# A change to a kernel

A Trainium2 kernel in raw Bass. Each change is traced through the code before it is run; then its result is given, and at the end why.

## The inputs

The reference program's inputs, by name, type and shape:

~~~text
x: float32 [4, 512, 512]
ctx_1024: float32 [4, 512, 256]
L0_attn_wq: float32 [512, 512]
L0_attn_wk: float32 [64, 512]
L0_attn_wv: float32 [64, 512]
L0_attn_wo: float32 [512, 512]
L0_attn_bq: float32 [512]
L0_attn_bk: float32 [64]
L0_attn_bv: float32 [64]
L0_xattn_in_proj_w: float32 [512, 256]
L0_xattn_conv_w: float32 [512, 1, 4]
L0_xattn_conv_b: float32 [512]
L0_xattn_x_proj_w: float32 [48, 512]
L0_xattn_dt_proj_w: float32 [512, 16]
L0_xattn_dt_proj_b: float32 [512]
L0_xattn_A_log: float32 [512, 16]
L0_xattn_D: float32 [512]
L0_ffn_Wg: float32 [1408, 512]
L0_ffn_Wu: float32 [1408, 512]
L0_ffn_Wd: float32 [512, 1408]
L0_ffn_Wr: float32 [8, 512]
L0_ffn_Ag: float32 [8, 16, 512]
L0_ffn_Bg: float32 [8, 1408, 16]
L0_ffn_Au: float32 [8, 16, 512]
L0_ffn_Bu: float32 [8, 1408, 16]
L0_ffn_Ad: float32 [8, 16, 1408]
L0_ffn_Bd: float32 [8, 512, 16]
~~~

## The kernel

This version passes the check below. Parts that the changes do not touch are left out, as marked.

~~~python
from contextlib import ExitStack
import concourse.bass as bass
from concourse import mybir
F32 = mybir.dt.float32
BF16 = mybir.dt.bfloat16
ALU = mybir.AluOpType
ACT = mybir.ActivationFunctionType
AX = mybir.AxisListType
P = 128
BATCH, L, D = 4, 512, 512
HEADS, KV_HEADS, HD = 16, 2, 32
NT = L // P
KT = D // P
MT = HEADS * HD // P
HPT = P // HD
# ... lines 16 to 22 left out
DFF = 1408
FT = DFF // P
NE, LR = 8, 16
EPS = 1e-5
SCALE = HD ** -0.5
# ... lines 28 to 35 left out
VD = KV_HEADS * HD
# ... lines 37 to 40 left out
    return [float(c) for c in fit.convert(kind=np.polynomial.Polynomial).coef]
POLY = log1p_coefficients(9)
NPOLY = len(POLY)
EVAL = [(0, 0)]
for _f in range(FT):
    EVAL += [(_f, 1)] + [(_f + 1, 0)] * (_f + 1 < FT) + [(_f, 2)]
EVAL_AT = {fk: e for e, fk in enumerate(EVAL)}
EVALS = len(EVAL)
STEPS = MT * NT * 2
# ... lines 50 to 67 stand in the diff
        pieces += [("mul", n), ("run", n), ("out", n)]
    assert sum(counts) == len(pieces), (sum(counts), len(pieces))
    slots, at, k = [{"dve": [], "bc": [], "decay": [], "add": []} for _ in range(SLOTS)], {}, 0
    for s, count in enumerate(counts):
        for piece in pieces[k:k + count]:
            slots[s]["dve"].append(piece)
            at[piece] = s
        k += count
    for n in range(NS):
        slots[between(at["poly", NPOLY - 4] if n < 2 else at["out", n - 2], at["mul", n])]["bc"].append(n)
        slots[between(at["poly", NPOLY + 1] if n < 2 else at["run", n - 2], at["run", n])]["decay"].append(n)
        slots[at["out", n]]["add"].append(n)
    return slots
# ... lines 81 to 83 left out
IN_EVALS = [(0, 2, 1)[k] if e >= POLY_AT and f <= LAST_TILE else 0 for e, (f, k) in enumerate(EVAL)]
IN_DOWN = 22
FREE_DOWN = 1
LAST_STEPS = 1
IN_DOWN_FIRST = 13
PLAN_FIRST = plan([0] * DOWN + spread_over(IN_DOWN_FIRST, FT) +
                  spread_over(PIECES - IN_DOWN_FIRST, STEPS - LAST_STEPS) + [0] * LAST_STEPS)
PLAN_NEXT = plan(IN_EVALS + spread_over(IN_DOWN, FT - FREE_DOWN) + [0] * FREE_DOWN +
                 spread_over(PIECES - sum(IN_EVALS) - IN_DOWN, STEPS - LAST_STEPS) + [0] * LAST_STEPS)
def projections(f):
    raw = f - 1 if 1 <= f <= MT + KV_HEADS else None
    back = f - 2 if 2 <= f <= MT + KV_HEADS + 1 else None
    return raw, back, {MT + KV_HEADS + 2: 0, MT + KV_HEADS + 3: 1}.get(f)
def broadcasts(slots, s):
    return [("bc", 2 * n + c) for n in slots[s]["bc"] for c in range(2)]
# ... lines 99 to 107 stand in the diff
        names += [("xin", j) for j in range(JT)] + [("dt", j) for j in range(JT)]
    else:
        if not last:
            names += [("xin", j) for j in range(XIN_EARLY)]
        names += [("yt", i) for i in range(NT)]
        if not last:
            names += [("xin", j) for j in range(XIN_EARLY, JT)]
        names += [("xt2", i) for i in range(NT)] + [("mask", k) for k in range(4)] + [("lowg", 0), ("lowu", 0)]
# ... lines 116 to 135 stand in the diff
def decoder_layer(nc, x, ctx_t, wq, wk, wv, wo, w_in, w_x, w_dt, w_lora, w_r, b_down, a_down, w_tiles, w_adapt, w_down,
                  vectors, constants, out):
    with ExitStack() as stack:
        def sb(name, shape, dt=F32):
            return stack.enter_context(nc.sbuf_tensor(name, shape, dt))
        def ps(name, shape):
            return stack.enter_context(nc.psum_tensor(name, shape, F32))
        def sem(name):
            return stack.enter_context(nc.semaphore(name))
        wq_sb = sb("wq_sb", [P, KT, HEADS * HD])
        wk_sb = sb("wk_sb", [P, KV_HEADS, KT, P])
        wv_sb = sb("wv_sb", [P, KT, P])
        wo_sb = sb("wo_sb", [P, MT, D])
# ... lines 149 to 154 left out
        ad_sb = sb("ad_sb", [P, FT, P])
# ... lines 156 to 167 left out
        xt = sb("xt", [P, KT, L])
        r1 = sb("r1", [P, 12, L])
        probs, xn, hb = r1[:, 0:4, :], r1[:, 8:12, :], r1[:, 0:FT, :]
        probs_t = [r1[:, 4 + k, :] for k in range(4)] + [xt[:, k, :] for k in range(4)]
        attn_t, down_low = xn, r1[:, FT, :]
        xn_att = sb("xn_att", [P, NT, D])
        r2 = sb("r2", [P, 15, L])
        keys, q_t, q_raw, rope_tmp = r2[:, 0:8, :], r2[:, 8:12, :], r2[:, 12:14, :], r2[:, 14, :]
# ... lines 176 to 179 left out
        v_sb = sb("v_sb", [P, NT, KV_HEADS * HD])
# ... lines 181 to 192 left out
        split_f = sb("split_f", [P, L])
# ... lines 194 to 205 left out
        row_inv = sb("row_inv", [P, 4, HPT])
# ... lines 207 to 216 left out
        loaded = {k: sem("loaded_" + k) for k in ("vec", "const", "in", "att", "mamba", "ffn", "ctx", "x")}
# ... lines 218 to 221 left out
        consts_ready = sem("consts_ready")
        conv_halved = sem("conv_halved")
        work_full = [sem("work_full0"), sem("work_full1")]
        work_free = [sem("work_free0"), sem("work_free1")]
        norm_chain = {k: sem("norm_chain_" + k) for k in ("att", "z", "ffn")}
        rstd_ready = {k: sem("rstd_ready_" + k) for k in ("att", "z", "ffn")}
        xn_ready = {k: sem("xn_ready_" + k) for k in ("att", "z", "ffn")}
        xt_ready = {k: sem("xt_ready_" + k) for k in ("att", "ffn")}
        q_raw_ready = sem("q_raw_ready")
# ... lines 231 to 236 stand in the diff
        v_ready = sem("v_ready")
        scores_ready = sem("scores_ready")
        max_chain = sem("max_chain")
        bias_ready = sem("bias_ready")
        exp_done = sem("exp_done")
        inv_chain = sem("inv_chain")
        pt_full = sem("pt_full")
        pt_ready = sem("pt_ready")
        pv_done = sem("pv_done")
# ... lines 246 to 285 left out
        class Count:
# ... lines 287 to 294 left out
            def end(self):
                assert self.n == self.per, (self.semaphore, self.n, self.per)
# ... lines 297 to 319 left out
        def _(sp):
            def load_ctx(b):
                if not first_batch(b):
                    sp.wait_ge(qk_ready, b * (MT + KV_HEADS))
# ... lines 324 to 328 left out
            def load_w(t, f):
                if f >= 2:
                    sp.wait_ge(gu_ready, t * EVALS + EVAL_AT[f - 2, 0] + 1)
                else:
                    sp.wait_ge(scores_ready, t * STEPS + 1)
                sp.dma_start(w_sb[:, f % 2, :], w_tiles[f]).then_inc(w_loaded[f % 2], 16)
            def load_wb(t, f):
                if f >= 2:
                    sp.wait_ge(gu_ready, t * EVALS + EVAL_AT[f - 2, 2] + 1)
                sp.dma_start(wb_sb[:, f % 2, :], w_adapt[f]).then_inc(wb_loaded[f % 2], 16)
            def load_wd(t, f):
                if f >= 2:
                    sp.wait_ge(wd_used, t * FT + f - 1)
                else:
                    sp.wait_ge(scores_ready, t * STEPS + 1)
                sp.dma_start(wd_sb[:, f % 2, :], w_down[f]).then_inc(wd_loaded[f % 2], 16)
            def ffn_loads(t):
                for f in range(2, FT):
                    load_w(t, f)
                    load_wb(t, f)
                for f in range(FT):
# ... lines 350 to 356 left out
            sp.dma_start(wk_sb[:], wk).then_inc(loaded["att"], 16)
            sp.dma_start(wv_sb[:], wv).then_inc(loaded["att"], 16)
            sp.dma_start(wo_sb[:], wo).then_inc(loaded["att"], 16)
# ... lines 360 to 376 left out
        def _(pool):
# ... lines 378 to 382 left out
            def add_states(b, slot):
                for n in slot["add"]:
# ... lines 385 to 389 left out
                    nc.gpsimd.tensor_tensor(y_sb[:], y_sb[:], state[:, n % 2, :, :], ALU.add).then_inc(y_added, 1)
            def clear_keys(b):
# ... lines 392 to 394 left out
                nc.gpsimd.memset(keys, 0.0).then_inc(keys_zero, 1)
            def attention(b, slots):
                for s in range(STEPS):
                    add_states(b, slots[ATT + s])
                inverse_deviation("z", b)
            pool.wait_ge(loaded["const"], 16)
            inverse_deviation("att", 0)
            clear_keys(0)
            for f in range(FT):
                add_states(0, PLAN_FIRST[DOWN + f])
            attention(0, PLAN_FIRST)
            with pool.Fori(0, BATCH - 1) as t:
                inverse_deviation("ffn", t)
                for e in range(EVALS):
                    inverse_deviation("att", t + 1, [i for i in range(NT) if NORM_SLOTS[i] == e])
                    add_states(t + 1, PLAN_NEXT[e])
                clear_keys(t + 1)
                for f in range(FT):
                    add_states(t + 1, PLAN_NEXT[DOWN + f])
                attention(t + 1, PLAN_NEXT)
            inverse_deviation("ffn", BATCH - 1)
        @block.scalar
        def _(act):
            def to_sbuf(dst, src, name, b, ffn=False):
                bank = use(name, b, ffn)[0]
                return nc.scalar.activation(dst, src, ACT.Copy).then_inc(work_free[bank], 1)
            def conv_tap(b, tiles):
                for j in tiles:
                    bank = filled(act, ("xin", j), b)
                    nc.scalar.activation(xin_sb[:, j, :], ps_w[:, bank, :], ACT.Copy).then_inc(tap_ready, 1)
# ... lines 425 to 431 left out
            def split_first(b):
                act.wait_ge(xdbl_full, b + 1)
                nc.scalar.activation(xdt_sb[:], ps_b[:, 1, :], ACT.Copy).then_inc(xdt_ready, 1)
# ... lines 435 to 438 left out
            def softplus_parts(b, tiles):
# ... lines 440 to 449 left out
                if JT - 1 in tiles:
                    act.wait_ge(softplus_chain, (b + 1) * 2 * JT)
                    nc.scalar.activation(scrap_a[:], vec[0:1, 0:1], ACT.Copy).then_inc(softplus_in, 1)
            def scan_inputs(b, slot):
                move_bc(b, slot)
                make_decay(b, slot)
            def move_bc(b, slot):
                for n in slot["bc"]:
                    for c in range(2):
                        if n >= 2:
                            act.wait_ge(scan_chain, b * 3 * NS + 3 * (n - 2) + (1 if c == 0 else 3))
                        elif not first_batch(b):
                            act.wait_ge(scan_chain, b * 3 * NS)
                        bank = filled(act, ("bc", 2 * n + c), b)
                        nc.scalar.activation(bc_sb[:, n % 2, c, :], ps_w[:, bank, :], ACT.Copy)\
                            .then_inc(work_free[bank], 1)
            def make_decay(b, slot):
                for n in slot["decay"]:
                    if n == 0:
                        act.wait_ge(dt_ready, b + 1)
                    if n >= 2:
                        act.wait_ge(scan_chain, b * 3 * NS + 3 * (n - 2) + 2)
                    for j in range(JT):
                        nc.scalar.activation(decay[:, n % 2, j, 1:L], dt_sb[:, j, 1:L], ACT.Exp,
                                             scale=decay_rate[:, j, n:n + 1]).then_inc(decay_ready, 1)
            def transposed(kind, name, b, ffn):
                for i in range(NT):
                    bank = filled(act, (name, i), b, ffn)
                    nc.scalar.activation(xt[:, :, i * P:(i + 1) * P],
# ... lines 479 to 486 stand in the diff
                    if n >= 2:
                        act.wait_ge(qk_ready, b * (MT + KV_HEADS) + n - 1)
                    elif not first_batch(b):
# ... lines 490 to 495 stand in the diff
                    nc.scalar.activation(q_raw[:, 0, :], ps_b[:, 0, :], ACT.Identity,
                                         bias=vec[:, V_BV:V_BV + 1]).then_inc(v_moved, 1)
            def attention(b, slots):
                def exponents(s):
                    i = (s // 2) % NT
                    act.wait_ge(bias_ready, b * STEPS + s + 1)
                    if s >= 2:
                        act.wait_ge(inv_chain, b * STEPS + s - 1)
                    for k in range(2):
                        if s >= 2:
                            act.wait_ge(pt_full, b * 2 * STEPS + 2 * (s - 2) + k + 1)
# ... lines 507 to 510 left out
                def move_transposed(s):
                    i = (s // 2) % NT
                    for k in range(2):
                        act.wait_ge(pt_full, b * 2 * STEPS + 2 * s + k + 1)
                        if s >= 4:
                            act.wait_ge(pv_done, b * (STEPS // 2) + s // 2 - 1)
                        nc.scalar.activation(probs_t[(2 * s + k) % 8][:, 0:(i + 1) * P],
                                             ps_b[:, k, 0:(i + 1) * P], ACT.Copy).then_inc(pt_ready, 1)
                def move_output(g):
                    m, i = g // NT, g % NT
                    bank = filled(act, ("pv", g), b)
                    nc.scalar.activation(attn_t[:, m, i * P:(i + 1) * P], ps_w[:, bank, P:2 * P], ACT.Copy)\
                        .then_inc(inv_moved, 1)
                for s in range(STEPS + 4):
                    if 2 <= s < STEPS + 2:
                        move_transposed(s - 2)
                    if s < STEPS:
                        move_bc(b, slots[ATT + s])
                        exponents(s)
                    for g in value_groups(s):
# ... lines 531 to 539 stand in the diff
                nc.scalar.activation(silu_z[i], hz[:, i, :], ACT.Tanh, scale=0.5).then_inc(tanh_z, 1)
            def ffn_masks(t):
                act.wait_ge(router_shift, t + 1)
                nc.scalar.activation(rt[:, 1, :, :], rt[:, 0, :, :], ACT.Exp).then_inc(router_exp, 1)
                for k in range(4):
                    bank = filled(act, ("mask", k), t, True)
                    nc.scalar.activation(mask_t[:, k, :], ps_w[:, bank, :], ACT.Copy).then_inc(work_free[bank], 1)
            def evaluate(t, e):
                f, k = EVAL[e]
# ... lines 549 to 557 left out
            act.dma_start(wq_sb[:], wq).then_inc(loaded["att"], 16)
            act.wait_ge(loaded["vec"], 16)
            nc.scalar.activation(decay_rate[:], vec[:, V_AL:V_AL + JT * NS].rearrange("p (j n) -> p j n", n=NS),
                                 ACT.Exp).then_inc(consts_ready, 1)
            act.wait_ge(conv_halved, 1)
            conv_tap(0, range(JT))
            act.wait_ge(loaded["const"], 16)
            nc.scalar.activation(ident_b[:], ident, ACT.Copy).then_inc(consts_ready, 1)
            nc.scalar.activation(mask_b[:], cst[:, C_MASK:C_MASK + P], ACT.Copy).then_inc(consts_ready, 1)
            nc.scalar.activation(sel_b[:], cst[:, C_SEL:C_SEL + 2 * NS], ACT.Copy).then_inc(consts_ready, 1)
            conv_gate(0)
# ... lines 569 to 576 stand in the diff
                transposed("ffn", "xt2", t, True)
                ffn_masks(t)
                evaluate(t, 0)
                conv_gate(t + 1)
                split_first(t + 1)
                for e in range(EVALS):
                    if e > 0:
                        evaluate(t, e)
# ... lines 585 to 592 stand in the diff
            for e in range(EVALS):
                evaluate(BATCH - 1, e)
        @block.tensor
        def _(pe):
            def project_in(b, tiles):
                pe.wait_ge(loaded["ctx"], 16 * b + 16)
                for j in tiles:
                    bank = fill(pe, ("xin", j), b)
                    for k in range(CT):
# ... lines 602 to 617 left out
            def broadcast_bc(b, slot):
                for n in slot["bc"]:
                    if n == 0:
                        pe.wait_ge(bc_stack_ready, b + 1)
                    for c in range(2):
                        bank = fill(pe, ("bc", 2 * n + c), b)
                        pick = sel_b[:, NS * c + n:NS * c + n + 1].to_broadcast([P, P])
                        nc.tensor.matmul(ps_w[:, bank, :], pick, bc_stack[:], start=True, stop=True)\
                            .then_inc(work_full[bank], 1)
            def transpose_normed(kind, name, b, ffn):
                src = xn if ffn else xn_att
                for i in range(NT):
                    pe.wait_ge(xn_ready[kind], b * NT + i + 1)
                    bank = fill(pe, (name, i), b, ffn)
                    for k in range(KT):
                        mm = nc.tensor.transpose(ps_w[:, bank, k * P:(k + 1) * P], src[:, i, k * P:(k + 1) * P], ident)
                    mm.then_inc(work_full[bank], 1)
            def xt_moved(name, b, ffn):
                for i in (NT - 2, NT - 1):
# ... lines 637 to 644 stand in the diff
                        xt_moved("xt", b, False)
                    bank = fill(pe, ("raw", raw), b)
                    for k in range(KT):
                        w = wq_sb[:, k, raw * P:(raw + 1) * P] if raw < MT else wk_sb[:, raw - MT, k, :]
                        mm = nc.tensor.matmul(ps_w[:, bank, :], w, xt[:, k, :], start=(k == 0), stop=(k == KT - 1))
                    mm.then_inc(work_full[bank], 1)
                if back is not None:
                    bank = fill(pe, ("back", back), b)
                    raw_bank, raw_count = use(("raw", back), b)
# ... lines 654 to 656 left out
                if values == 0:
                    if not first_batch(b):
                        pe.wait_ge(down_ready, b)
                    for k in range(KT):
                        mm = nc.tensor.matmul(ps_b[:, 0, :], wv_sb[:, k, :], xt[:, k, :],
                                              start=(k == 0), stop=(k == KT - 1))
                    mm.then_inc(v_full, 1)
                if values == 1:
                    pe.wait_ge(v_moved, b + 1)
                    for i in range(NT):
                        mm = nc.tensor.transpose(ps_b[:, 0, i * P:(i + 1) * P], q_raw[:, 0, i * P:(i + 1) * P], ident)
# ... lines 668 to 673 stand in the diff
                    if s >= 2:
                        pe.wait_ge(exp_done, b * 2 * STEPS + 2 * (s - 2) + 2)
                    elif not first_batch(b):
                        pe.wait_ge(x3_ready, b * NT - 2 + 2 * s)
                    width = (i + 1) * P
                    first_key = (m * KV_HEADS // MT) * HPT + 2 * pair
                    if 2 * width <= L:
                        both = ps_a[:, 2 * (s % 2), 0:2 * width].rearrange("p (k l) -> p k l", k=2)
                        nc.tensor.matmul(both, q_t[:, m, i * P:(i + 1) * P], keys[:, first_key:first_key + 2, 0:width],
# ... lines 683 to 685 left out
                    else:
                        for k in range(2):
                            nc.tensor.matmul(score_place(s, k), q_t[:, m, i * P:(i + 1) * P],
                                             keys[:, first_key + k, 0:width], start=True, stop=False)
# ... lines 690 to 692 left out
                def transpose_probs(s):
                    i = (s // 2) % NT
                    for k in range(2):
                        pe.wait_ge(exp_done, b * 2 * STEPS + 2 * s + k + 1)
                        if s >= 1:
                            pe.wait_ge(pt_ready, b * 2 * STEPS + 2 * (s - 1) + k + 1)
# ... lines 699 to 702 left out
                def weigh_values(g):
                    m, i = g // NT, g % NT
                    bank = fill(pe, ("pv", g), b)
                    pe.wait_ge(pt_ready, b * 2 * STEPS + 4 * g + 4)
                    kv = m * KV_HEADS // MT
                    pe.wait_ge(inv_chain, b * STEPS + 2 * g + 2)
                    for j in range(HPT):
                        nc.tensor.matmul(ps_w[j * HD:(j + 1) * HD, bank, P:2 * P],
                                         row_inv[:, g % 4, j:j + 1].to_broadcast([P, HD]), ident,
                                         start=True, stop=True, tile_position=(0, j * HD))
                    for kt in range(i + 1):
                        for j in range(HPT):
                            mm = nc.tensor.matmul(ps_w[j * HD:(j + 1) * HD, bank, 0:P],
                                                  v_sb[:, kt, kv * HD:(kv + 1) * HD],
                                                  probs_t[4 * (g % 2) + j][:, kt * P:(kt + 1) * P],
                                                  start=(kt == 0), stop=(kt == i), tile_position=(0, j * HD))
                    mm.then_inc(work_full[bank], 1)
                    nc.tensor.nop().then_inc(pv_done, 1)
                for s in range(STEPS + 4):
                    if s < STEPS:
                        scores(s)
                    if 2 <= s < STEPS + 2:
                        transpose_probs(s - 2)
                    if s < STEPS:
                        broadcast_bc(b, slots[ATT + s])
                    for g in value_groups(s):
# ... lines 729 to 735 stand in the diff
                pe.wait_ge(work_free[pv_bank], pv_count + 1)
                for m in range(MT):
                    mm = nc.tensor.matmul(ps_w[:, bank, :], attn_t[:, m, i * P:(i + 1) * P], wo_sb[:, m, :],
                                          start=(m == 0), stop=(m == MT - 1))
                mm.then_inc(work_full[bank], 1)
            def transpose_gated(t):
                pe.wait_ge(gated_ready, t * JT + JT)
                for i in range(NT):
                    bank = fill(pe, ("yt", i), t, True)
# ... lines 745 to 747 left out
            def base(t, f):
                slot = f % 2
                of_slot = (FT - slot + 1) // 2
                pe.wait_ge(w_loaded[slot], 16 * (t * of_slot + f // 2 + 1))
                if f >= 2:
                    pe.wait_ge(h_ready, t * EVALS + EVAL_AT[f - 2, 2] + 1)
                for half, at in ((0, WG), (1, WU)):
                    for k in range(KT):
                        mm = nc.tensor.matmul(ps_a[:, 2 * (f % 2) + half, :],
                                              w_sb[:, slot, at + k * P:at + (k + 1) * P], xt[:, k, :],
                                              start=(k == 0), stop=False, skip_group_check=True)
                mm.then_inc(gu_ready, 1)
            def add_slot(t, f, k):
                if k == 1:
                    of_slot = (FT - f % 2 + 1) // 2
                    pe.wait_ge(wb_loaded[f % 2], 16 * (t * of_slot + f // 2 + 1))
                pe.wait_ge(h_ready, t * EVALS + EVAL_AT[f, k - 1] + 1)
# ... lines 765 to 769 left out
            def down_adapters(t, f):
                pe.wait_ge(h_ready, t * EVALS + EVAL_AT[f, 2] + 1)
                for k in (1, 2):
                    mm = nc.tensor.matmul(ps_b[:, k - 1, :], ad_sb[:, f, :], hk[:, (2 * f + k - 1) % 4, :],
                                          start=(f == 0), stop=(f == FT - 1), skip_group_check=True)
                mm.then_inc(d_done, 1)
            def ffn_head(t):
                transpose_normed("ffn", "xt2", t, True)
                for i in range(NT):
                    bank, count = use(("xt2", i), t, True)
                    pe.wait_ge(work_free[bank], count + 1)
                    for k in range(KT):
                        mm = nc.tensor.matmul(ps_b[:, 0, i * NE:(i + 1) * NE], xt[:, k, i * P:(i + 1) * P],
# ... lines 783 to 785 left out
            def ffn_masks(t):
# ... lines 787 to 793 left out
                for half, name in ((0, "lowg"), (1, "lowu")):
                    bank = fill(pe, (name, 0), t, True)
                    for k in range(KT):
                        mm = nc.tensor.matmul(ps_w[:, bank, :], lora_sb[:, half, k, :], xt[:, k, :],
                                              start=(k == 0), stop=(k == KT - 1))
                    mm.then_inc(work_full[bank], 1)
            def ffn_tiles(t, b, slots):
                pe.wait_ge(low_ready, 4 * t + 4)
                if b is not None:
                    pe.wait_ge(xdt_ready, b + 1)
                def beside(e):
                    if b is not None:
                        broadcast_bc(b, slots[e])
                        project_dt(b, [j for _, j in dt_uses(e)])
                beside(0)
                for f in range(FT):
                    add_slot(t, f, 1)
                    beside(EVAL_AT[f, 1])
# ... lines 812 to 823 stand in the diff
                        mm = nc.tensor.matmul(ps_a[:, i, :], hb[:, f, i * P:(i + 1) * P], wd_sb[:, f % 2, :],
                                              start=(f == 0), stop=False, skip_group_check=True)
# ... lines 826 to 832 stand in the diff
                                     start=False, stop=True, skip_group_check=True).then_inc(out_full, 1)
            pe.wait_ge(loaded["in"], 16)
            project_in(0, range(JT))
            pe.wait_ge(loaded["mamba"], 32)
            project_x(0)
# ... lines 838 to 846 stand in the diff
                project_in(t + 1, range(XIN_EARLY))
                transpose_gated(t)
                project_in(t + 1, range(XIN_EARLY, JT))
                ffn_head(t)
                ffn_masks(t)
                project_x(t + 1)
                ffn_tiles(t, t + 1, PLAN_NEXT)
                attention(t + 1, PLAN_NEXT)
            transpose_gated(BATCH - 1)
# ... lines 856 to 859 left out
        def _(dve):
            tt, ts, stt = nc.vector.tensor_tensor, nc.vector.tensor_scalar, nc.vector.scalar_tensor_tensor
            def deviation(kind, b, src, i):
# ... lines 863 to 868 left out
                ts(var_eps[:, i:i + 1], mv[:, i, 1:2], EPS, None, ALU.add).then_inc(norm_chain[kind], 1)
# ... lines 870 to 878 left out
            def convolve(b, tiles):
                for j in tiles:
# ... lines 881 to 883 left out
                    for back in range(1, TAPS):
                        tap = conv_half[:, TAPS * j + TAPS - 1 - back:TAPS * j + TAPS - back]
                        stt(conv_sb[:, j, back:L], xin_sb[:, j, 0:L - back], tap, conv_sb[:, j, back:L],
                            ALU.mult, ALU.add).then_inc(conv_chain, 1)
                        dve.wait_ge(conv_chain, (b * JT + j) * 3 + back)
            def activate(b):
                for j in range(JT):
                    dve.wait_ge(conv_tanh, b * JT + j + 1)
                    stt(u_sb[:, j, :], exp_v[:, j, :], 1.0, conv_sb[:, j, :], ALU.add, ALU.mult).then_inc(u_ready, 1)
            def split_bc(b):
# ... lines 894 to 897 left out
                chain.link(dve, tt(split_f[64:128, :], xdt_sb[64:128, :], split_b[64:128, :], ALU.subtract))
                nc.vector.tensor_copy(bc_stack[64:96, :], split_f[64:96, :])
                chain.link(dve, nc.vector.tensor_copy(split_b[96:128, :], split_f[96:128, :]))
                tt(bc_stack[96:128, :], split_f[96:128, :], split_b[96:128, :], ALU.subtract).then_inc(bc_stack_ready, 1)
                chain.end()
            def scan_piece(b, piece):
                kind, n = piece
                if kind == "poly":
# ... lines 906 to 908 left out
                    elif n < NPOLY:
                        dve.wait_ge(poly_chain, b * (NPOLY + 2) + n)
                        stt(du_sb[:].rearrange("p j l -> p (j l)"), du_sb[:].rearrange("p j l -> p (j l)"),
                            POLY[NPOLY - 1 - n], exp_v.rearrange("p j l -> p (j l)"), ALU.add, ALU.mult)\
                            .then_inc(poly_chain, 1)
                    elif n == NPOLY:
                        dve.wait_ge(poly_chain, b * (NPOLY + 2) + n)
                        tt(dt_sb[:], du_sb[:], relu_v, ALU.add).then_inc(poly_chain, 1)
                    else:
                        dve.wait_ge(poly_chain, b * (NPOLY + 2) + n)
                        tt(du_sb[:], dt_sb[:], u_sb, ALU.mult).then_inc(poly_chain, 1)
# ... lines 920 to 923 left out
                if kind == "mul":
# ... lines 925 to 932 left out
                    tt(state[:, n % 2, :, :], du_sb[:], row, ALU.mult).then_inc(scan_chain, 1)
                elif kind == "run":
# ... lines 935 to 937 left out
                    nc.vector.tensor_tensor_scan(flat, decay[:, n % 2, :, :].rearrange("p j l -> p (j l)"), flat, 0.0,
                                                 ALU.mult, ALU.add).then_inc(scan_chain, 1)
                else:
                    bank, count = use(("bc", 2 * n + 1), b)
                    dve.wait_ge(work_free[bank], count + 1)
                    dve.wait_ge(scan_chain, base + 2)
                    row = bc_sb[:, n % 2, 1, :].unsqueeze(1).to_broadcast([P, JT, L])
                    tt(state[:, n % 2, :, :], state[:, n % 2, :, :], row, ALU.mult).then_inc(scan_chain, 1)
            def rotate(b, f):
                total = MT + KV_HEADS
                _, n, values = projections(f)
                if n is not None:
                    raw_bank, raw_count = use(("raw", n), b)
# ... lines 951 to 970 stand in the diff
                    nc.vector.tensor_copy(v_sb[:], ps_b[:, 0, :].rearrange("p (i d) -> p i d", i=NT)[:, :, 0:VD])\
                        .then_inc(v_ready, 1)
            def attention(b, slots):
                def maxima(s):
                    i = (s // 2) % NT
                    dve.wait_ge(scores_ready, b * STEPS + s + 1)
                    width = (i + 1) * P
                    both = (ps_a[:, 2 * (s % 2), 0:2 * width].rearrange("p (k l) -> p k l", k=2) if 2 * width <= L
                            else ps_a[:, 2 * (s % 2):2 * (s % 2) + 2, 0:width])
                    nc.vector.tensor_reduce(neg_max[:, s % 2, :], both, AX.X, ALU.max).then_inc(max_chain, 1)
                    dve.wait_ge(max_chain, b * STEPS + s + 1)
                    ts(bias_max[:, s % 2, :], neg_max[:, s % 2, :], -SCALE, None, ALU.mult).then_inc(bias_ready, 1)
                def invert_sums(s):
                    dve.wait_ge(exp_done, b * 2 * STEPS + 2 * s + 2)
                    nc.vector.reciprocal(row_inv[:, (s // 2) % 4, 2 * (s % 2):2 * (s % 2) + 2], row_sum[:, s % 2, :])\
                        .then_inc(inv_chain, 1)
                def divide(g):
                    m, i = g // NT, g % NT
                    bank = use(("pv", g), b)[0]
                    dve.wait_ge(inv_moved, b * MT * NT + g + 1)
                    place = attn_t[:, m, i * P:(i + 1) * P]
                    tt(place, ps_w[:, bank, 0:P], place, ALU.mult).then_inc(work_free[bank], 1)
                def gate_stages(i):
                    if i < NT:
                        first_sum(b, i)
                        deviation("z", b, xa, i)
                    if 1 <= i < NT + 1:
# ... lines 998 to 1004 stand in the diff
                        invert_sums(s - 1)
                    if s < STEPS:
# ... lines 1007 to 1015 stand in the diff
                if not first_batch(b):
                    dve.wait_ge(stored, b * 16 * NT)
            def first_sum(b, i):
                bank = filled(dve, ("op", i), b)
                tt(xa[:, i, :], ps_w[:, bank, :], xa[:, i, :], ALU.add).then_inc(work_free[bank], 1)
                bank, count = use(("op", i), b)
                dve.wait_ge(work_free[bank], count + 1)
            def gate_y(b, j):
                dve.wait_ge(tanh_z, b * NT + j + 1)
                stt(silu_z[j], silu_z[j], 1.0, hz[:, j, :], ALU.add, ALU.mult).then_inc(z_chain, 1)
# ... lines 1026 to 1029 left out
            def second_sum(t):
                for i in range(NT + 1):
                    if i < NT:
                        bank, count = use(("yt", i), t, True)
                        dve.wait_ge(work_full[bank], count + 1)
                        tt(xb[:, i, :], ps_w[:, bank, :], xa[:, i, :], ALU.add).then_inc(work_free[bank], 1)
# ... lines 1036 to 1040 left out
            def route(t):
# ... lines 1042 to 1052 left out
                tt(logits, raw, spread(rs[:, 0, :]), ALU.subtract).then_inc(router_shift, 1)
                dve.wait_ge(router_exp, t + 1)
                then(nc.vector.tensor_reduce(rs[:, 1, :], prob, AX.X, ALU.add))
                then(nc.vector.reciprocal(rs[:, 2, :], rs[:, 1, :]))
                then(tt(prob, prob, spread(rs[:, 2, :]), ALU.mult))
                def pick(source, weight, winner):
                    then(nc.vector.tensor_reduce(weight, source, AX.X, ALU.max))
                    then(tt(rank, source, spread(weight), ALU.is_equal))
                    then(tt(rank, rank, cand, ALU.mult))
                    then(nc.vector.tensor_reduce(rs[:, 5, :], rank, AX.X, ALU.max))
                    then(tt(winner, rank, spread(rs[:, 5, :]), ALU.is_equal))
                pick(prob, rs[:, 3, :], onehot)
                then(stt(tmp, onehot, -2.0, prob, ALU.mult, ALU.add))
                pick(tmp, rs[:, 4, :], second)
                then(tt(rt[:, 6], second, onehot, ALU.subtract))
                then(tt(rt[:, 7], onehot, spread(rs[:, 3, :]), ALU.mult))
                then(tt(rt[:, 5], second, spread(rs[:, 4, :]), ALU.mult))
# ... lines 1070 to 1074 left out
            def mask_low(t):
# ... lines 1076 to 1078 left out
                for half, name in ((0, "lowg"), (1, "lowu")):
                    bank = filled(dve, (name, 0), t, True)
                    tt(low[:, 2 * half, :], ps_w[:, bank, :], mask_t[:, 0, :], ALU.mult).then_inc(low_ready, 1)
                    tt(low[:, 2 * half + 1, :], ps_w[:, bank, :], mask_t[:, 1, :], ALU.mult).then_inc(low_ready, 1)
                    dve.wait_ge(low_ready, 4 * t + 2 * half + 2)
                    nc.vector.tensor_copy(scrap[:], ps_w[0:1, bank, 0:1]).then_inc(work_free[bank], 1)
            def evaluate(t, e):
# ... lines 1086 to 1088 left out
                stt(gate[:, e % 2, :], gate[:, e % 2, :], 1.0, ps_a[:, bank, :], ALU.add, ALU.mult)\
                    .then_inc(gate_chain, 1)
                if k > 0 and f >= 2:
                    dve.wait_ge(d_done, t * FT + f - 1)
                dst = hb[:, f, :] if k == 0 else hk[:, (2 * f + k - 1) % 4, :]
                dve.wait_ge(gate_chain, t * EVALS + e + 1)
                tt(dst, gate[:, e % 2, :], ps_a[:, bank + 1, :], ALU.mult).then_inc(h_ready, 1)
            def weigh_down(t):
                dve.wait_ge(d_done, t * FT + FT)
                chain = Count(down_chain, 2, t)
                chain.inc(tt(mask_t[:, 2, :], ps_b[:, 0, :], mask_t[:, 2, :], ALU.mult))
                chain.link(dve, tt(mask_t[:, 3, :], ps_b[:, 1, :], mask_t[:, 3, :], ALU.mult))
                tt(down_low, mask_t[:, 2, :], mask_t[:, 3, :], ALU.add).then_inc(down_ready, 1)
                chain.end()
            def finish(t):
                for i in range(NT):
                    dve.wait_ge(out_full, t * NT + i + 1)
                    stt(xb[:, i, :], ps_a[:, i, :], 0.5, xb[:, i, :], ALU.mult, ALU.add).then_inc(x3_ready, 1)
# ... lines 1107 to 1116 left out
            normalize("att", 0, xa, xn_att)
            split_bc(0)
            for f in range(FT):
                rotate(0, f)
                for piece in PLAN_FIRST[DOWN + f]["dve"]:
                    scan_piece(0, piece)
            attention(0, PLAN_FIRST)
            with dve.Fori(0, BATCH - 1) as t:
# ... lines 1125 to 1131 left out
                for e in range(1, EVALS):
# ... lines 1133 to 1135 left out
                    if e in NORM_SLOTS:
                        dve.wait_ge(loaded["x"], 16 * t + 32)
                        deviation("att", t + 1, xa, NORM_SLOTS.index(e))
                    for piece in PLAN_NEXT[e]["dve"]:
                        scan_piece(t + 1, piece)
                    if e in NORM_SLOTS:
                        scaled("att", t + 1, xa, xn_att, NORM_SLOTS.index(e))
                weigh_down(t)
                for f in range(FT):
                    rotate(t + 1, f)
                    for piece in PLAN_NEXT[DOWN + f]["dve"]:
                        scan_piece(t + 1, piece)
                finish(t)
                attention(t + 1, PLAN_NEXT)
# ... lines 1150 to 1156 left out
def constant_table():
# ... lines 1158 to 1161 left out
    half = HD // 2
    for m in range(P):
        if m % HD < half:
# ... lines 1165 to 1177 left out
def kernel(**inputs):
# ... lines 1179 to 1182 left out
    def rows(w):
# ... lines 1184 to 1186 left out
    wk4 = [rows(np.tile(a["L0_attn_wk"][g * HD:(g + 1) * HD].T, (1, HPT))) for g in range(KV_HEADS)]
    xw = a["L0_xattn_x_proj_w"].T
    bc = xw[:, RANK:]
    w_x = rows(np.concatenate([xw[:, :RANK], np.zeros((DI, 16), np.float32), bc, bc, bc], axis=1))
    w_dt = np.zeros((P, DI), np.float32)
    w_dt[:RANK] = a["L0_xattn_dt_proj_w"].T
    def adapters(w):
        return rows(w.reshape(NE * LR, D).T)
    wg, wu = rows(a["L0_ffn_Wg"].T), rows(a["L0_ffn_Wu"].T)
# ... lines 1196 to 1199 left out
    for f in range(FT):
        cols = slice(f * P, (f + 1) * P)
        tiles.append(np.concatenate([wg[:, :, cols].reshape(P, -1), wu[:, :, cols].reshape(P, -1)], axis=1))
        tile_adapters.append(np.concatenate([bg[:, cols], bu[:, cols]], axis=1))
    vectors = np.concatenate([
# ... lines 1205 to 1208 left out
        np.stack([np.tile(a["L0_attn_bk"][g * HD:(g + 1) * HD], HPT) for g in range(KV_HEADS)], axis=1),
        np.tile(a["L0_attn_bv"], P // VD)[:, None],
    ], axis=1)
    arrays = {
        "x": a["x"],
        "ctx_t": a["ctx_1024"].transpose(0, 2, 1),
        "wq": rows(a["L0_attn_wq"].T),
        "wk": np.stack(wk4, axis=1),
        "wv": rows(np.tile(a["L0_attn_wv"].T, (1, P // VD))),
        "wo": rows(a["L0_attn_wo"].T),
        "w_in": rows(a["L0_xattn_in_proj_w"].T),
# ... lines 1220 to 1222 left out
        "w_r": rows(a["L0_ffn_Wr"].T),
        "b_down": a["L0_ffn_Bd"].transpose(0, 2, 1).reshape(NE * LR, D),
        "a_down": rows(ad),
        "w_tiles": np.stack(tiles),
        "w_adapt": np.stack(tile_adapters),
        "w_down": a["L0_ffn_Wd"].T.reshape(FT, P, D),
# ... lines 1229 to 1239 left out
~~~

## The check

Each version is built for the chip and then run in the instruction-level simulator with its race detector on. The run must end, and the outputs must be finite and agree with the reference within bounds. A version can fail by a data race, a semaphore race, a deadlock, NaN or inf, wrong values, a read of memory that it has not written, or a refusal by the build. The simulator fills memory that was never written with NaN and refuses most reads of bytes that still belong to an earlier tile.

## Change 1, to the kernel above

~~~diff
--- before.py
+++ after.py
@@ -50,18 +50,19 @@
 DOWN = EVALS
 ATT = DOWN + FT
 SLOTS = ATT + STEPS
-NORM_SLOTS = [EVAL_AT[FT - NT + i, 2] for i in range(NT)]
+NORM_SLOTS = [EVAL_AT[FT - 1 - NT + i, 2] for i in range(NT)]
 DT_SLOTS = (2, 3)
 POLY_AT = 4
 LAST_TILE = FT - 1
 PV_AT = 5
-OUT_AT = STEPS - 2
+OUT_AT = (STEPS - 1, STEPS + 1, STEPS + 2, STEPS + 3)
 XIN_EARLY = JT - 1
 def between(free, used):
     for s in range(free + 1, used):
         if s >= EVALS or EVAL[s][1] == 1:
             return s
-    return max(free, min(free + 1, used - 1))
+    assert used > free
+    return min(free + 1, used)
 def plan(counts):
     pieces = [("poly", k) for k in range(NPOLY + 2)]
     for n in range(NS):
@@ -99,9 +100,11 @@
 def dt_uses(e):
     return [("dt", j) for j in range(JT) if DT_SLOTS[j * len(DT_SLOTS) // JT] == e]
 def out_tiles(s):
-    return [(s - OUT_AT) // 2] if s >= OUT_AT and (s - OUT_AT) % 2 == 0 else []
+    return [OUT_AT.index(s)] if s in OUT_AT else []
 def value_groups(s):
-    return [(s - PV_AT) // 2] if s >= PV_AT and (s - PV_AT) % 2 == 0 else []
+    if s == PV_AT + STEPS - 3:
+        return [STEPS // 2 - 1]
+    return [(s - PV_AT) // 2] if PV_AT <= s < PV_AT + STEPS - 3 and (s - PV_AT) % 2 == 0 else []
 def uses_of(first, last):
     names = []
     if first:
@@ -116,20 +119,20 @@
         if not last:
             for e in range(EVALS):
                 names += broadcasts(PLAN_NEXT, e) + dt_uses(e)
+            names += [("xt", i) for i in range(NT)]
     if not last:
         slots = PLAN_FIRST if first else PLAN_NEXT
         for f in range(FT):
-            if f == 0:
+            if f == 0 and first:
                 names += [("xt", i) for i in range(NT)]
             raw, back, _ = projections(f)
+            names += broadcasts(slots, DOWN + f)
             names += [("raw", raw)] * (raw is not None) + [("back", back)] * (back is not None)
-            names += broadcasts(slots, DOWN + f)
         for s in range(STEPS + 4):
             if s < STEPS:
                 names += broadcasts(slots, ATT + s)
             names += [("pv", g) for g in value_groups(s)]
             names += [("op", i) for i in out_tiles(s)]
-        names += [("op", NT - 1)]
     return {name: k for k, name in enumerate(names)}
 USES_FIRST, USES_NEXT, USES_LAST = uses_of(True, False), uses_of(False, False), uses_of(False, True)
 assert len(USES_FIRST) % 2 == 0 and len(USES_NEXT) % 2 == 0
@@ -231,6 +234,7 @@
         rope_chain = sem("rope_chain")
         qk_ready = sem("qk_ready")
         keys_zero = sem("keys_zero")
+        keys_ready = sem("keys_ready")
         v_full = sem("v_full")
         v_moved = sem("v_moved")
         v_turned = sem("v_turned")
@@ -479,8 +483,6 @@
                                          ps_w[:, bank, :].rearrange("p (k l) -> p k l", k=KT), ACT.Copy)\
                         .then_inc(work_free[bank], 1)
             def project(b, f):
-                if f == 0:
-                    transposed("att", "xt", b, False)
                 n = projections(f)[0]
                 if n is not None:
                     bank = filled(act, ("raw", n), b)
@@ -490,6 +492,15 @@
                         act.wait_ge(down_ready, b)
                     nc.scalar.activation(q_raw[:, n % 2, :], ps_w[:, bank, :], ACT.Identity,
                                          bias=vec[:, V_BQ + n:V_BQ + n + 1]).then_inc(work_free[bank], 1)
+                n = projections(f - 1)[1]
+                if n is not None and n >= MT:
+                    act.wait_ge(qk_ready, b * (MT + KV_HEADS) + n + 1)
+                    if n == MT:
+                        act.wait_ge(keys_zero, b + 1)
+                    for j in range(HPT):
+                        rows = slice(j * HD, (j + 1) * HD)
+                        op = nc.scalar.activation(keys[rows, (n - MT) * HPT + j, :], split_f[rows, :], ACT.Copy)
+                    op.then_inc(keys_ready, 1)
                 if projections(f)[2] == 0:
                     act.wait_ge(v_full, b + 1)
                     act.wait_ge(qk_ready, (b + 1) * (MT + KV_HEADS))
@@ -531,9 +542,7 @@
                         move_output(g)
                     if s < STEPS:
                         make_decay(b, slots[ATT + s])
-                    for i in out_tiles(s - 4):
-                        gate_z(b, i)
-                for i in range(1, NT):
+                for i in range(NT):
                     gate_z(b, i)
             def gate_z(b, i):
                 act.wait_ge(xn_ready["z"], b * NT + i + 1)
@@ -569,8 +578,11 @@
             split_first(0)
             softplus_parts(0, range(JT))
             for f in range(FT):
+                if f == 0:
+                    transposed("att", "xt", 0, False)
+                move_bc(0, PLAN_FIRST[DOWN + f])
                 project(0, f)
-                scan_inputs(0, PLAN_FIRST[DOWN + f])
+                make_decay(0, PLAN_FIRST[DOWN + f])
             attention(0, PLAN_FIRST)
             with act.Fori(0, BATCH - 1) as t:
                 conv_tap(t + 1, range(JT))
@@ -585,8 +597,11 @@
                     scan_inputs(t + 1, PLAN_NEXT[e])
                     softplus_parts(t + 1, [j for _, j in dt_uses(e)])
                 for f in range(FT):
+                    if f == 0:
+                        transposed("att", "xt", t + 1, False)
+                    move_bc(t + 1, PLAN_NEXT[DOWN + f])
                     project(t + 1, f)
-                    scan_inputs(t + 1, PLAN_NEXT[DOWN + f])
+                    make_decay(t + 1, PLAN_NEXT[DOWN + f])
                 attention(t + 1, PLAN_NEXT)
             transposed("ffn", "xt2", BATCH - 1, True)
             ffn_masks(BATCH - 1)
@@ -637,8 +652,6 @@
                     bank, count = use((name, i), b, ffn)
                     pe.wait_ge(work_free[bank], count + 1)
             def project(b, f):
-                if f == 0:
-                    transpose_normed("att", "xt", b, False)
                 raw, back, values = projections(f)
                 if raw is not None:
                     if raw == 0:
@@ -668,6 +681,7 @@
                     mm.then_inc(v_turned, 1)
             def attention(b, slots):
                 pe.wait_ge(qk_ready, (b + 1) * (MT + KV_HEADS))
+                pe.wait_ge(keys_ready, (b + 1) * KV_HEADS)
                 pe.wait_ge(v_ready, b + 1)
                 def scores(s):
                     m, i, pair = s // (2 * NT), (s // 2) % NT, s % 2
@@ -729,7 +743,6 @@
                         weigh_values(g)
                     for i in out_tiles(s):
                         project_out(b, i)
-                project_out(b, NT - 1)
             def project_out(b, i):
                 bank = fill(pe, ("op", i), b)
                 pv_bank, pv_count = use(("pv", (MT - 1) * NT + i), b)
@@ -812,12 +825,18 @@
                     if f + 1 < FT:
                         base(t, f + 1)
                         beside(EVAL_AT[f + 1, 0])
+                    if f == FT - 1:
+                        down_adapters(t, f - 1)
                     add_slot(t, f, 2)
                     beside(EVAL_AT[f, 2])
-                    if f > 0:
+                    if 0 < f < FT - 1:
                         down_adapters(t, f - 1)
+                if b is not None:
+                    transpose_normed("att", "xt", b, False)
                 down_adapters(t, FT - 1)
                 for f in range(FT):
+                    if b is not None:
+                        broadcast_bc(b, slots[DOWN + f])
                     of_slot = (FT - f % 2 + 1) // 2
                     pe.wait_ge(wd_loaded[f % 2], 16 * (t * of_slot + f // 2 + 1))
                     for i in range(NT):
@@ -826,7 +845,6 @@
                     mm.then_inc(wd_used, 1)
                     if b is not None:
                         project(b, f)
-                        broadcast_bc(b, slots[DOWN + f])
                 pe.wait_ge(down_ready, t + 1)
                 for i in range(NT):
                     nc.tensor.matmul(ps_a[:, i, :], down_low[:, i * P:(i + 1) * P], bd_sb[:],
@@ -838,9 +856,10 @@
             project_dt(0, range(JT))
             pe.wait_ge(consts_ready, 6)
             pe.wait_ge(loaded["att"], 64)
+            transpose_normed("att", "xt", 0, False)
             for f in range(FT):
+                broadcast_bc(0, PLAN_FIRST[DOWN + f])
                 project(0, f)
-                broadcast_bc(0, PLAN_FIRST[DOWN + f])
             attention(0, PLAN_FIRST)
             pe.wait_ge(loaded["ffn"], 64)
             with pe.Fori(0, BATCH - 1) as t:
@@ -951,20 +970,14 @@
                     dve.wait_ge(work_free[raw_bank], raw_count + 1)
                     tt(rope_tmp, q_raw[:, n % 2, :], cos_t, ALU.mult).then_inc(rope_chain, 1)
                     bank = filled(dve, ("back", n), b)
+                    if n > MT:
+                        dve.wait_ge(keys_ready, b * KV_HEADS + n - MT)
                     part = q_t[:, n, :] if n < MT else split_f[:]
                     tt(part, ps_w[:, bank, :], sin_t, ALU.mult).then_inc(work_free[bank], 1)
                     dve.wait_ge(rope_chain, b * total + n + 1)
                     bank, count = use(("back", n), b)
                     dve.wait_ge(work_free[bank], count + 1)
-                    if n < MT:
-                        tt(part, part, rope_tmp, ALU.add).then_inc(qk_ready, 1)
-                    else:
-                        if n == MT:
-                            dve.wait_ge(keys_zero, b + 1)
-                        for j in range(HPT):
-                            rows = slice(j * HD, (j + 1) * HD)
-                            op = tt(keys[rows, (n - MT) * HPT + j, :], split_f[rows, :], rope_tmp[rows, :], ALU.add)
-                        op.then_inc(qk_ready, 1)
+                    tt(part, part, rope_tmp, ALU.add).then_inc(qk_ready, 1)
                     dve.wait_ge(qk_ready, b * total + n + 1)
                 if values == 1:
                     dve.wait_ge(v_turned, b + 1)
@@ -998,7 +1011,7 @@
                         scaled("z", b, xa, hz, i - 1)
                     if i >= 2:
                         gate_y(b, i - 2)
-                for s in range(OUT_AT + 2 * NT):
+                for s in range(STEPS + 4):
                     if s < STEPS:
                         maxima(s)
                     if 1 <= s <= STEPS:
@@ -1007,9 +1020,8 @@
                         for piece in slots[ATT + s]["dve"]:
                             scan_piece(b, piece)
                     for g in value_groups(s):
-                        if g < MT * NT:
-                            divide(g)
-                    for i in out_tiles(s - 1):
+                        divide(g)
+                    for i in out_tiles(s):
                         gate_stages(i)
                 gate_stages(NT)
                 gate_stages(NT + 1)
~~~

### Trace

1. Hunks in order.
- Constants: `NORM_SLOTS` one tile earlier, `OUT_AT` a tuple, and `between` gains an assert and a different fallback.
- `out_tiles`/`value_groups`: the last pv group and the op tiles move.
- `uses_of`: order of the names xt, bc, raw, back and op, which sets the ps_w bank numbering.
- New semaphore `keys_ready`.
- ScalarE: key copy `split_f` to `keys` inside `project`; `gate_z` after the loop; `transposed`, `move_bc`, `make_decay` reordered.
- TensorE: `transpose_normed` hoisted, `broadcast_bc` before `project`, a `keys_ready` wait, `project_out` inside the loop, `down_adapters(9)` earlier.
- VectorE: `rotate` adds into `split_f`; loop bounds and `gate_stages` placement change.

2. Numbers. NT=4, MT=4, FT=11, STEPS=32, EVALS=33. EVAL_AT[f,2]=3f+3 for f<10, with (10,1)=31 and (10,2)=32. `NORM_SLOTS` goes from 24, 27, 30, 32 to 21, 24, 27, 30. VectorE and GpSimd read the same list, so `inverse_deviation("att", t+1, ...)` still meets `deviation` in the same slot. Does `loaded["x"]` arrive in time at e=21? The x load is in a left-out part. If it sat behind `load_wb(t, 10)`, which needs `gu_ready` past e=27, VectorE held at 24 would already have blocked the passing version. That placement is excluded; nothing printed places it between 21 and 24.

3. `between`: can `used > free` fail? Pieces number 12+48=60 (NPOLY=10). `out n-2` and `mul n` are four apart, `run n-2` and `run n` six, `poly 11` and `run 0` two. PLAN_NEXT puts 2, 0, 1 pieces in the evals from e=4: 30 in all, then 22 over 10 slots (at most 3 if spread evenly). poly 11 (index 11) falls in e=15; run 0 (index 13) in e=16. So free=15, used=16, and the result is 16. In PLAN_FIRST, poly 11 is in DOWN and run 0 (index 13) is past the 13 pieces of DOWN. The assert holds.

4. Inputs may now share their consumer's slot. Does a cycle arise? At e=16, ScalarE does `evaluate`, then decay 0 after `dt_ready`; VectorE does its evaluate, then run 0. ScalarE's slot needs nothing later from VectorE. For n>=2, `move_bc` waits for `out n-2`, and the assert puts that in an earlier slot. In ATT slot s, `make_decay` follows `exponents(s)` (bias_ready s+1, set before the pieces) and `move_output`, whose group needs `inv_chain` and `pt_ready` from earlier steps. In DOWN, `make_decay` follows `project(f)`, which is examined in step 6. No cycle.

5. Bank order. First batch: names are xt, then per f bc, raw, back; TensorE runs `transpose_normed`, then `broadcast_bc`, `project`. Next batches: evals' bc/dt, then xt, then the same; TensorE places xt after `beside(32)`. ScalarE runs `transposed`, `move_bc`, `project`. Attention: bc, pv, op on each side. Name counts do not change, so the parity assert keeps its result. Numbering agrees.

6. Keys. `projections(f - 1)[1]` gives n=f-3: n=4 at f=7, n=5 at f=8; f=0 gives None. ScalarE at f=7 waits `qk_ready` b*6+5, set by VectorE `rotate(6)`, and `keys_zero` b+1. It makes four 32-row copies at equal partitions, then raises `keys_ready`. Each copy is fp32 [32,512] in SBUF on both sides, legal for ScalarE; the Trainium skill states its queue is strict FIFO. VectorE `rotate(7)` waits `keys_ready` b*2+1 before overwriting `split_f`. ScalarE reaches f=7 through `move_bc` at DOWN+7, which needs only earlier scan slots; TensorE issues that broadcast before `project(7)`. At f=8 ScalarE waits qk_ready 6 from `rotate(7)`, and neither waits on the other's future.

7. Removed waits: VectorE loses `keys_zero`; the writer is now ScalarE, which has it. Who else relied on `qk_ready` to mean finished keys? TensorE scores now also wait `keys_ready` (b+1)*2. Does the next `split_bc` overwrite `split_f` under the last copy? TensorE's wait precedes `scores`, and VectorE `maxima` waits `scores_ready`, so the read is ordered transitively. `load_ctx` uses `qk_ready` for a buffer defined in left-out lines; keys stay live through attention long after that wait, so it cannot be protecting them.

8. Hoisted transposes. ScalarE writes `xt`, which FFN `base` reads. `base(10)` is issued in the f=9 trip, and `transpose_normed` comes after add_slot(10,2) on TensorE; the skill says matmuls complete in program order. The copy waits on the transpose's `work_full`, so every base read is over. `xn_ready` is complete by e=30. `project` at raw==0 keeps `xt_moved`, and V at f=8 is later. With b None both new calls are skipped.

9. `down_adapters`: f=1..9 run tiles 0..8, f=10 runs 9 before `add_slot(10,2)`, then tile 10. Each tile runs once. Tile 9 waits h_ready 31 (e=30), whose gate/up matmuls were issued at f=9. VectorE e=31 needs d_done 9, reached at f=9. Tile 10 still waits e=32 before the down matmuls restart ps_a.

10. Attention tail. Groups: s=5,7,...,33 give 0..14; s=34 gives 15. Group 15 needs steps 30 and 31, transposed and moved by ScalarE at s=32, 33; inv_chain 32 comes at VectorE s=32. Op tiles: s=31, 33, 34, 35 need groups 12, 13, 14, 15, issued at 29, 31, 33, 34. Bank sequence: pv13, op0, pv14, op1, pv15, op2, op3. pv15 waits for pv14's divide (VectorE s=33), op2 for op1's first_sum (s=33), op3 for pv15's divide (s=34).

11. `gate_z` now follows ScalarE's whole loop: does VectorE's `gate_y(0)` block it? `gate_stages(2)` runs at s=34 after `divide(15)`, which has already consumed ScalarE's `move_output(15)`. ScalarE s=35 has no group, then `gate_z(0)` needs xn_ready z 1, written at VectorE s=33. `gate_z(1)` needs scaled z 1, issued before `gate_y(0)`. At s=31 `gate_stages(0)` waits op0, whose inputs precede. GpSimd reaches z after its add slots, all ended by slot 30. The wait chain finishes.

12. Aliases of `hz` and `silu_z` are left out. gate_stages(2) still follows divide(15), scaled z 2 still follows op3, and gate_z(0) is later than before, so no printed ordering is loosened.

13. No fault found. The riskiest new access is ScalarE's read of `split_f` against VectorE's rewrite for n=5; `dve.wait_ge(keys_ready, b * KV_HEADS + n - MT)` closes it. The forecast is a pass, with residual doubt in the unseen load and alias lines.

Verdict before the run: it passes the check (chance of passing: 85 in 100).

### Result

The version passed the check.

## Why change 1 passed

A near version deadlocked:

~~~text
DeadlockException: Deadlock detected!
simulate(): machine quiescent with 6 timeline(s) still parked — deadlock:
  Core 0: PE waits for ACT, ACT waits for DVE, DVE waits for PE.
  The program has branches, so an instruction said to be still to come may never run.
  Core 0: PE is stuck at I-4307 (EventSemaphore, just before kernel.py:667): work_free0 (Sem119) is 64 and must be >= 65. ACT I-1290 (Activation, kernel.py:428) adds 1 on each pass of its loop, and ACT is stuck in that loop at I-1801; 51 more instructions would add to it.
[cut]
~~~

From that version to this one:

~~~diff
--- before.py
+++ after.py
@@ -62,5 +62,6 @@
         if s >= EVALS or EVAL[s][1] == 1:
             return s
-    return max(free, min(free + 1, used - 1))
+    assert used > free
+    return min(free + 1, used)
 def plan(counts):
     pieces = [("poly", k) for k in range(NPOLY + 2)]
~~~

The easiest place to break is the new ScalarE order in the down slots: `move_bc` now comes before `project(f)`. For n>=2, `move_bc` waits on `scan_chain` for piece `out n-2`. VectorE issues a down slot's pieces only after `rotate`, and that needs the slot's `back` matmul, which TensorE now issues after the slot's `broadcast_bc`. The raw projection that `rotate(f)` reads was already moved by ScalarE in `project(f - 1)`.

So the input must sit strictly after the slot that frees its buffer. `assert used > free` with `return min(free + 1, used)` gives `free + 1`.

The near version returned `max(free, min(free + 1, used - 1))`, which is `free` itself when `used` equals `free + 1`. That can happen in the down slots: 22 pieces over 10 slots force a slot of at least three, while `out n-2` and `mul n` are four apart. ScalarE then waits for a piece behind VectorE's `rotate`, VectorE waits for TensorE's `back` result, and TensorE waits for a bank that ScalarE must free.

The message gives this ring, "PE waits for ACT, ACT waits for DVE, DVE waits for PE", with `work_free0` at 64, needing 65. It does not print ScalarE's and VectorE's waits, so which slot closed the ring is not shown. The rule comes from the code: an engine's wait must not depend on work behind its own later instructions.

On a chip. No chip run of this version is shown, and a pass in the simulator leaves that open.

The trace in hindsight. Step 4 decided it: `move_bc` must wait only for a piece of an earlier slot. Its result is true for this version, but its words "the assert puts that in an earlier slot" credit the assert alone. With `used` equal to `free + 1` the assert holds and the old return would still give `free`; it is the new return that moves the input to `free + 1`. Step 4 also did not name the ring through `project`, `rotate` and the `back` matmul that this placement breaks.

The counts in steps 2, 3, 6, 9 and 10 recount correctly. The pass settles, for the simulator, the doubts resting on left-out lines: the x load in step 2, `load_ctx` in step 7 and the aliases in step 12.

To carry over. When a wait is moved ahead of other work on its engine within a slot, check that what it waits for is never placed in that same slot behind that work on another engine, including where the free and use slots are adjacent.
